# A change to a kernel

A Trainium2 kernel in raw Bass. Each change is traced through the code before it is run; then its result is given, and at the end why.

## The inputs

From the reference program:

~~~python
kernel_name = 'mk_hybrid_d2_jaxref_r8_6a91c1'
~~~

The reference program's inputs, by name, type and shape:

~~~text
L0_attn_a_x: float32 [16, 256, 128]
L0_attn_a_norm_attn_w: float32 [128]
L0_attn_a_Wq: float32 [128, 128]
L0_attn_a_Wk: float32 [128, 32]
L0_attn_a_Wv: float32 [128, 32]
L0_attn_a_Wo: float32 [128, 128]
L0_attn_a_qn_w: float32 [8]
L0_attn_a_kn_w: float32 [8]
L0_attn_a_ssm_norm_w: float32 [128]
L0_attn_a_Wx: float32 [128, 320]
L0_attn_a_Wdt: float32 [64, 128]
L0_attn_a_bdt: float32 [128]
L0_attn_a_A_log: float32 [128, 128]
L0_attn_a_Dp: float32 [128]
L0_attn_a_Wsel: float32 [128, 128]
L0_attn_a_bsel: float32 [128]
L0_attn_a_sel_gate: float32 [128]
L0_attn_a_Wimp: float32 [128, 128]
L0_attn_a_bimp: float32 [128]
L0_attn_a_Wg: float32 [128, 128]
L0_attn_a_bg: float32 [128]
L0_attn_a_Wout: float32 [128, 128]
L0_attn_a_norm_ffn_w: float32 [128]
L0_attn_a_W1: float32 [128, 1024]
L0_attn_a_W2: float32 [512, 128]
L0_attn_b_g_ln: float32 [128]
L0_attn_b_Wq: float32 [128, 128]
L0_attn_b_Wkv: float32 [128, 256]
L0_attn_b_Wo: float32 [128, 128]
L0_ffn_wqkv: float32 [2, 128, 1536]
L0_ffn_q_scale: float32 [2, 64]
L0_ffn_k_scale: float32 [2, 64]
L0_ffn_wo: float32 [2, 512, 128]
L0_ffn_ln_g: float32 [2, 128]
L0_ffn_ln_b: float32 [2, 128]
L0_ffn_w1: float32 [2, 128, 682]
L0_ffn_b1: float32 [2, 682]
L0_ffn_w2: float32 [2, 341, 128]
L0_ffn_b2: float32 [2, 128]
L1_attn_a_qkv_w: float32 [384, 128]
L1_attn_a_qkv_b: float32 [384]
L1_attn_a_proj_w: float32 [128, 128]
L1_attn_a_proj_b: float32 [128]
L1_attn_b_Wq: float32 [128, 128]
L1_attn_b_bq: float32 [128]
L1_attn_b_Wk: float32 [128, 128]
L1_attn_b_bk: float32 [128]
L1_attn_b_Wv: float32 [128, 128]
L1_attn_b_bv: float32 [128]
L1_attn_b_Wo: float32 [128, 128]
L1_attn_b_bo: float32 [128]
L1_attn_b_Wrf: float32 [1, 16, 8, 64]
L1_ffn_Wr: float32 [8, 128]
L1_ffn_br: float32 [8]
L1_ffn_W1: float32 [8, 512, 128]
L1_ffn_b1: float32 [8, 512]
L1_ffn_W2: float32 [8, 128, 512]
L1_ffn_b2: float32 [8, 128]
L1_ffn_gamma: float32 [128]
L1_ffn_beta: float32 [128]
~~~

## The kernel

This version passes the check below. Parts that the changes do not touch are left out, as marked.

~~~python
from contextlib import ExitStack
import numpy as np
import concourse.bass as bass
from concourse import mybir
F32 = mybir.dt.float32
BF16 = mybir.dt.bfloat16
U32 = mybir.dt.uint32
ACT = mybir.ActivationFunctionType
ALU = mybir.AluOpType
AX_X = mybir.AxisListType.X
BATCH, SEQ, DIM = 16, 256, 128
TOKENS = BATCH * SEQ
TILE = 512
TILES = TOKENS // TILE
HEADS, HEAD_DIM = 16, 8
# ... lines 16 to 18 left out
GELU_SET = "gelu_and_others"
SILU_SET = "silu_and_others"
SIGMOID_SET = "sigmoid_and_others"
class Steps:
    def __init__(self, k, role, steps, trips):
        self.sem, self.base = k.shared(role, len(steps) * (trips + 1))
# ... lines 25 to 27 left out
    def at(self, trip, step):
        return trip * self.count + (self.base + self.count + self.place[step] + 1)
    def before(self, trip, step):
        return trip * self.count + (self.base + self.place[step] + 1)
    def skip(self, eng, trip, *steps):
        eng.wait_ge(self.sem, self.at(trip, steps[0]) - 1)
        eng.sem_inc(self.sem, len(steps))
    def prime(self, eng):
        eng.sem_inc(self.sem, self.count)
class Count:
    def __init__(self, k, role, total):
        self.sem, self.base = k.shared(role, total)
    def at(self, n):
        return self.base + n
class Region:
    def __init__(self, tensor, columns):
        self.tensor, self.columns, self.used = tensor, columns, 0
# ... lines 45 to 47 left out
        at = self.used
# ... lines 49 to 57 left out
        self.table = None
# ... lines 59 to 69 left out
        sem, base = self.roles[role]
        self.roles[role][1] = base + total
        return sem, base
def tok(i, width, extra=0):
    return bass.ds(i * width + extra, width)
def copy_dram_stage(k, name, pairs):
    landed = [Count(k, f"landed{n}", 16) for n in range(len(pairs))]
    with k.nc.Block() as block:
        @block.sync
        def _(sp):
            for n, (dst, src) in enumerate(pairs):
# ... lines 81 to 87 stand in the diff
    act_order = [("sq", t) for t in range(ahead)]
    for t in tiles:
        pe_order += [("var", t)] + ([("center", t + ahead)] if center and t + ahead < TILES else [])
        act_order += [("ln", t), ("exp", t)] + ([("sq", t + ahead)] if t + ahead < TILES else [])
    biased = any(b is not None for _, _, b in outs)
    pe_s = Steps(k, "sums", [f"{s}{t}" for s, t in pe_order], 1)
    act_s = Steps(k, "roots", [f"{s}{t}" for s, t in act_order], 1)
    dve_s = Steps(k, "scaled", [f"{s}{t}" for t in tiles for s in (("z", "b") if biased else ("z",))], 1)
    k.arena.reset()
    sq = [k.arena.take(TILE) for _ in range(bufs)]
    rs = [k.arena.take(TILE) for _ in range(bufs)]
    pre = [k.arena.take(TILE) for _ in range(bufs)]
    cbank = [k.psum[:, u, :] for u in range(bufs)]
    vbank = [k.psum[:, bufs + u, :] for u in range(bufs)]
    def columns(ap, t):
        return ap[:, t * TILE:(t + 1) * TILE]
    with nc.Block() as block:
        @block.tensor
        def _(pe):
            pe_s.prime(pe)
            for what, t in pe_order:
                if what == "center":
                    if t >= bufs:
                        pe.wait_ge(dve_s.sem, dve_s.at(0, f"z{t - bufs}"))
                    pe.matmul(cbank[t % bufs], k.c["center"], columns(src, t), start=True, stop=True)\
                        .then_inc(pe_s.sem, 1)
                else:
                    pe.wait_ge(act_s.sem, act_s.at(0, f"sq{t}"))
                    if t >= bufs:
                        pe.wait_ge(act_s.sem, act_s.at(0, f"ln{t - bufs}"))
# ... lines 118 to 120 left out
        def _(act):
            act_s.prime(act)
            k.load_table(act, EXP_LN)
            for what, t in act_order:
                if what == "sq":
                    if center:
                        act.wait_ge(pe_s.sem, pe_s.at(0, f"center{t}"))
                    if t >= bufs:
                        act.wait_ge(pe_s.sem, pe_s.at(0, f"var{t - bufs}"))
                    act.activation(sq[t % bufs], cbank[t % bufs] if center else columns(src, t), ACT.Square)\
                        .then_inc(act_s.sem, 1)
                elif what == "ln":
                    act.wait_ge(pe_s.sem, pe_s.at(0, f"var{t}"))
                    if t >= bufs:
                        act.wait_ge(dve_s.sem, dve_s.at(0, f"z{t - bufs}"))
                    act.activation(rs[t % bufs], vbank[t % bufs], ACT.Ln, bias=k.c[eps]).then_inc(act_s.sem, 1)
                else:
                    act.wait_ge(act_s.sem, act_s.at(0, f"ln{t}"))
                    act.activation(rs[t % bufs], rs[t % bufs], ACT.Exp, scale=-0.5).then_inc(act_s.sem, 1)
        @block.vector
        def _(dve):
            dve_s.prime(dve)
            for t in tiles:
                dve.wait_ge(act_s.sem, act_s.at(0, f"exp{t}"))
                if biased and t >= bufs:
                    dve.wait_ge(dve_s.sem, dve_s.at(0, f"b{t - bufs}"))
                for dst, w, b in outs:
                    to = pre[t % bufs] if b is not None else columns(dst, t)
                    c = cbank[t % bufs] if center else columns(src, t)
                    if w is None:
                        last = dve.tensor_tensor(to, c, rs[t % bufs], ALU.mult)
                    else:
                        last = dve.scalar_tensor_tensor(out=to, in0=c, scalar=w, in1=rs[t % bufs],
                                                        op0=ALU.mult, op1=ALU.mult)
# ... lines 155 to 162 stand in the diff
    normed, rotary = qn is not None, rope is not None
    sides = ["q", "k"]
    pe_steps = ["q", "k", "v"]
    act_steps = ["copy"]
    dve_steps = ["vcopy"]
# ... lines 168 to 185 left out
    dve_s = Steps(k, "vectors", dve_steps, TILES)
# ... lines 187 to 198 left out
    dst = {"q": q, "k": kk}
    def two(ap):
        return ap.rearrange("p (b t) -> p b t", b=2)
    def both(table):
# ... lines 203 to 205 left out
    with nc.Block() as block:
        @block.tensor
        def _(pe):
            pe_s.prime(pe)
            with pe.Fori(0, TILES) as i:
                for s in sides:
                    r, step = bank_read(s)
                    pe.wait_ge(r.sem, r.before(i, step))
                    pe.matmul(bank[s], weight[s], src[:, tok(i, TILE)], start=True, stop=True).then_inc(pe_s.sem, 1)
                pe.wait_ge(act_s.sem, act_s.at(i, "copy"))
# ... lines 216 to 236 left out
        def _(act):
            act_s.prime(act)
            k.load_table(act, EXP_LN)
            with act.Fori(0, TILES) as i:
                act.wait_ge(pe_s.sem, pe_s.before(i, "v"))
                act.copy(zt, src[:, tok(i, TILE)]).then_inc(act_s.sem, 1)
                for s in sides:
# ... lines 244 to 251 left out
                    to = flat[s] if rotary else dst[s][:, tok(i, TILE)]
                    act.activation(to, bank[s], ACT.Identity, bias=bias[s] if bias[s] is not None else 0.0)\
                        .then_inc(act_s.sem, 1)
                if normed:
                    for s in sides:
                        act.wait_ge(pe_s.sem, pe_s.at(i, f"mean_{s}"))
                        act.wait_ge(dve_s.sem, dve_s.before(i, f"{'add' if rotary else 'nrm'}_{s}"))
                        act.activation(rs[s], bank[f"mean_{s}"], ACT.Ln, bias=k.c[eps]).then_inc(act_s.sem, 1)
# ... lines 260 to 262 left out
        def _(dve):
            dve_s.prime(dve)
            with dve.Fori(0, TILES) as i:
# ... lines 266 to 276 left out
                if rotary:
                    for s in sides:
# ... lines 279 to 282 left out
                        dve.tensor_tensor(two(rs[s]) if not normed else two(rs[s]), two(bank[f"rot_{s}"]),
                                          both(rope[2]), ALU.mult).then_inc(dve_s.sem, 1)
# ... lines 285 to 290 left out
            def _(pool):
                pool_s.prime(pool)
                with pool.Fori(0, TILES) as i:
                    for s in sides:
                        r, step = (dve_s, f"nrm_{s}") if normed else (act_s, f"id_{s}")
                        pool.wait_ge(r.sem, r.at(i, step))
                        pool.wait_ge(dve_s.sem, dve_s.before(i, f"add_{s}"))
                        pool.tensor_tensor(two(cosd[s]), two(flat[s]), both(rope[1]), ALU.mult)\
                            .then_inc(pool_s.sem, 1)
def attention_stage(k, name, q, kk, v, out, causal, scale, bv=None):
# ... lines 301 to 328 left out
    def rows(g):
# ... lines 330 to 332 left out
    with nc.Block() as block:
# ... lines 334 to 464 left out
            def trip(i, more, back):
                exponential(i, 0)
                if back:
                    reciprocal(i - 1)
                else:
                    act_s.skip(act, i, "ln", "recip")
                exponential(i, 1)
                shifts(i, 1)
                exponential(i, 2)
                if more:
                    shifts(i + 1, 0)
                exponential(i, 3)
# ... lines 477 to 485 left out
        def _(dve):
# ... lines 487 to 495 left out
            def reduce(b, n):
# ... lines 497 to 503 left out
                to = mx[jj][:, c, 64 * a:64 * a + 64].rearrange("p (u r) -> p u r", u=2)[:, :, 2 * jj:2 * jj + 2]
                dve.tensor_reduce(to, mbank[:, :, :, 0:keys], AX_X, ALU.max).then_inc(dve_m.sem, 1)
            def heads_out(b):
                dve.wait_ge(act_s.sem, act_s.at(b + 1, "recip"))
                to = out[:, bass.ds(b * SEQ, SEQ)]
                dve.tensor_tensor(to, obank[:, 0:SEQ], recip, ALU.mult).then_inc(dve_o.sem, 1)
                if bv is not None:
                    dve.wait_ge(dve_o.sem, dve_o.at(b, "out"))
                    dve.tensor_scalar(to, to, bv, None, ALU.add).then_inc(dve_o.sem, 1)
# ... lines 513 to 524 left out
        def _(pool):
# ... lines 526 to 530 left out
            with pool.Fori(0, BATCH // 2) as ii:
                for par in range(2):
# ... lines 533 to 539 left out
                    for j in range(4):
                        to = vm[par][:, :, j, :].rearrange("p c (g j d) -> p c g j d", g=4, j=4)
# ... lines 542 to 545 left out
def output_stage(k, name, parts, add_to, dst, factor=None, bias=None):
    nc = k.nc
    pe_s = Steps(k, "products", ["m0", "m1"], TILES // 2)
    dve_s = Steps(k, "added", ["a0", "a1"], TILES // 2)
    with nc.Block() as block:
        @block.tensor
        def _(pe):
            pe_s.prime(pe)
            with pe.Fori(0, TILES // 2) as i:
                for u in range(2):
                    pe.wait_ge(dve_s.sem, dve_s.before(i, f"a{u}"))
                    for n, (w, src, off) in enumerate(parts):
                        last = pe.matmul(k.psum[:, u, :], w, src[:, bass.ds(i * (2 * TILE) + (u * TILE + off), TILE)],
                                         start=(n == 0), stop=(n == len(parts) - 1))
                    last.then_inc(pe_s.sem, 1)
        @block.vector
        def _(dve):
            dve_s.prime(dve)
            with dve.Fori(0, TILES // 2) as i:
                for u in range(2):
                    cols = bass.ds(i * (2 * TILE) + u * TILE, TILE)
                    dve.wait_ge(pe_s.sem, pe_s.at(i, f"m{u}"))
                    dve.scalar_tensor_tensor(out=dst[:, cols], in0=k.psum[:, u, :],
# ... lines 569 to 575 stand in the diff
    for n in tiles:
        pe_steps += [f"act{n}", f"lin{n}"]
        act_steps += [f"f{n}"]
# ... lines 579 to 585 stand in the diff
    abank = [k.psum[:, n, :] for n in range(3)]
    lbank = [k.psum[:, 3 + n, :] for n in range(3)]
    obank = k.psum[:, 6, :]
    N = len(widths)
    def earlier(steps, i, prefix, n, back):
        return steps.at(i, f"{prefix}{n - back}") if n >= back else steps.before(i, f"{prefix}{n - back + N}")
    with nc.Block() as block:
        @block.tensor
        def _(pe):
            pe_s.prime(pe)
            with pe.Fori(0, TILES) as i:
                for n, w in enumerate(widths):
                    at = sum(widths[:n])
                    back = 3 if n >= 3 else None
                    last_user = max(m for m in tiles if m % 3 == n % 3)
                    pe.wait_ge(dve_s.sem, dve_s.at(i, f"h{n - 3}") if back else dve_s.before(i, f"h{last_user}"))
# ... lines 602 to 605 left out
                pe.wait_ge(dve_s.sem, dve_s.before(i, "sum"))
# ... lines 607 to 612 left out
        def _(act):
            act_s.prime(act)
            k.load_table(act, table)
            with act.Fori(0, TILES) as i:
                for n, w in enumerate(widths):
                    act.wait_ge(pe_s.sem, pe_s.at(i, f"act{n}"))
                    if n >= 2:
                        act.wait_ge(dve_s.sem, dve_s.at(i, f"h{n - 2}"))
                    else:
                        act.wait_ge(dve_s.sem, dve_s.before(i, f"h{max(m for m in tiles if m % 2 == n % 2)}"))
                    b = b_act[0:w, n:n + 1] if b_act is not None else 0.0
                    act.activation(gate[n % 2][0:w, :], abank[n % 3][0:w, :], func, bias=b).then_inc(act_s.sem, 1)
        @block.vector
# ... lines 626 to 631 stand in the diff
                    dve.wait_ge(act_s.sem, act_s.at(i, f"f{n}"))
                    b = b_lin[0:w, n:n + 1] if b_lin is not None else 1.0
                    dve.scalar_tensor_tensor(out=hid[n][0:w, :], in0=lbank[n % 3][0:w, :], scalar=b,
                                             in1=gate[n % 2][0:w, :],
# ... lines 636 to 654 stand in the diff
    us, trips = range(4), TILES // 4
    pe_s = Steps(k, "logits", [f"logits{u}" for u in us], trips)
    act_s = Steps(k, "tokens", [f"copy{u}" for u in us], trips)
    dve_s = Steps(k, "kept", [f"lg{u}" for u in us], trips)
# ... lines 659 to 661 left out
    with nc.Block() as block:
        @block.tensor
        def _(pe):
            pe_s.prime(pe)
            with pe.Fori(0, trips) as i:
                for u in us:
                    pe.wait_ge(act_s.sem, act_s.at(i, f"copy{u}"))
                    pe.wait_ge(dve_s.sem, dve_s.before(i, f"lg{u}"))
                    for j in range(4):
                        pe.matmul(lbank[u][:, j, :], zt[u][:, j * 128:(j + 1) * 128], w["wr"], start=True, stop=False)
                        last = pe.matmul(lbank[u][:, j, :], k.c["ones"][0:1, :], w["br"][0:1, :], start=False,
                                         stop=True)
                    last.then_inc(pe_s.sem, 1)
        @block.scalar
        def _(act):
            act_s.prime(act)
            with act.Fori(0, trips) as i:
                for u in us:
                    act.wait_ge(pe_s.sem, pe_s.before(i, f"logits{u}"))
                    act.copy(zt[u], z[:, bass.ds(i * (4 * TILE) + u * TILE, TILE)]).then_inc(act_s.sem, 1)
        @block.vector
        def _(dve):
            dve_s.prime(dve)
            with dve.Fori(0, trips) as i:
                for u in us:
                    dve.wait_ge(pe_s.sem, pe_s.at(i, f"logits{u}"))
                    dve.tensor_copy(lg[:, bass.ds(i * 16 + u * 4, 4), :], lbank[u]).then_inc(dve_s.sem, 1)
# ... lines 689 to 702 left out
    with nc.Block() as block:
        @block.vector
        def _(dve):
# ... lines 706 to 723 left out
            dve.tensor_scalar(den, ex, 1.0, None, ALU.add).then_inc(chain.sem, 1)
# ... lines 725 to 732 left out
            dve.tensor_tensor(R, first, second, ALU.add).then_inc(chain.sem, 1)
# ... lines 734 to 737 left out
        def _(act):
            k.load_table(act, EXP_LN)
            act.wait_ge(chain.sem, chain.at(12))
            act.activation(ex, diff, ACT.Exp).then_inc(weighed.sem, 1)
        @block.tensor
        def _(pe):
            pe.wait_ge(chain.sem, chain.at(18))
            for b in range(8):
                for j in range(4):
                    last = pe.transpose(k.psum[0:EXPERTS, b, j * 128:(j + 1) * 128], R[:, 4 * b + j, :], k.c["ident"])
                last.then_inc(turned.sem, 1)
def experts_stage(k, name, z, w, R, RT, out):
    nc = k.nc
    ex, quads = range(EXPERTS), range(4)
    pe_steps, act_steps, dve_steps = [], ["zcopy", "rtcopy"], []
# ... lines 753 to 759 left out
    dve_s = Steps(k, "weighed", dve_steps, TILES)
# ... lines 761 to 773 left out
    with nc.Block() as block:
# ... lines 775 to 825 left out
        def _(act):
            act_s.prime(act)
            def trip(i, first):
                act.wait_ge(pe_s.sem, pe_s.before(i, f"h{EXPERTS - 1}_3"))
                act.copy(zt, z[:, tok(i, TILE)]).then_inc(act_s.sem, 1)
                act.copy(rt4[0:EXPERTS, :], RT[0:EXPERTS, tok(i, TILE)]).then_inc(act_s.sem, 1)
                for e in ex:
# ... lines 833 to 845 left out
                    else:
                        act.wait_ge(pe_s.sem, pe_s.at(i, "turn"))
                        act.copy(out[:, bass.ds(i * TILE - TILE, TILE)], turn).then_inc(act_s.sem, 1)
                    act.wait_ge(dve_s.sem, dve_s.before(i, f"a{EXPERTS - 1}"))
                    act.copy(r4, R[:, bass.ds(i * 4, 4), :]).then_inc(act_s.sem, 1)
                    act.wait_ge(pe_s.sem, pe_s.at(i, "base"))
                    act.wait_ge(pe_s.sem, pe_s.at(i, "turn"))
                    act.copy(acc, base).then_inc(act_s.sem, 1)
# ... lines 854 to 859 left out
        def _(dve):
            dve_s.prime(dve)
            with dve.Fori(0, TILES) as i:
                for e in ex:
# ... lines 864 to 868 left out
                    for j in quads:
                        last = dve.scalar_tensor_tensor(out=part(acc, j), in0=part(obank[e % 2], j),
                                                        scalar=r4[:, j, e:e + 1], in1=part(acc, j),
                                                        op0=ALU.mult, op1=ALU.add)
                    last.then_inc(dve_s.sem, 1)
def l1_ffn(k, name, w):
    norm_stage(k, f"{name}_ln", k.X, [(k.Z, None, None)], True, "eps5")
    k.arena.reset()
    R = k.arena.take(32 * EXPERTS).rearrange("p (t e) -> p t e", e=EXPERTS)
    RT = k.Y
# ... lines 879 to 886 stand in the diff
    groups["l1_ffn"] = {
        "w1": w1.transpose(2, 0, 1), "w2": w2.transpose(2, 0, 1).reshape(4, 128, EXPERTS, 128).transpose(1, 2, 0, 3),
        "b1": i[A + "b1"].reshape(EXPERTS, 4, 128).transpose(2, 0, 1), "b2": i[A + "b2"], "wr": i[A + "Wr"].T,
        "br": i[A + "br"].reshape(1, -1), "gamma": column(i[A + "gamma"]), "beta": column(i[A + "beta"])}
    groups["l0_ffn"] = l0_ffn_group(i)
    groups["l1_attn_b"] = l1_attn_b_group(i)
    groups["l0_attn_a"], groups["ssm_scan"] = l0_attn_a_groups(i)
# ... lines 894 to 915 stand in the diff
    pe_v = Steps(k, "values_in", ["v"], BATCH)
    pe_m = Steps(k, "maxima", [f"{s}{f}" for f in groups for s in ("m", "t")], BATCH)
# ... lines 918 to 924 left out
    dve_f = Steps(k, "rotated", ["cp1", "cp3", "cos0", "cos1", "clip", "cos2", "cos3"] + [f"qk{f}" for f in groups],
                  BATCH)
    dve_r = Steps(k, "row_maxima", [f"r{f}" for f in groups], BATCH)
# ... lines 928 to 933 stand in the diff
    def pairs(ap, n):
        return ap.rearrange("p (n t) -> p n t", n=n)
# ... lines 936 to 938 left out
    half = [take(TILE) for _ in groups]
# ... lines 940 to 942 left out
    qk = [pairs(k.Z[:, n * 2048:(n + 1) * 2048], 8) for n in range(2)]
# ... lines 944 to 958 left out
    def rows(g):
# ... lines 960 to 962 left out
        def _(dve):
            dve.memset(mx, 0.0).then_inc(cleared.sem, 1)
            for m, (scale, partner) in enumerate(((w["qs"], w["qp"]), (w["ks"], w["kp"]))):
                cols = slice(m * SEQ, (m + 1) * SEQ)
                dve.tensor_scalar(cos_w[:, cols], tables["cos"][:, cols], scale, None, ALU.mult)\
                    .then_inc(cleared.sem, 1)
                dve.tensor_scalar(sin_w[:, cols], tables["sin"][:, cols], partner, None, ALU.mult)\
                    .then_inc(cleared.sem, 1)
            dve.wait_ge(cleared.sem, cleared.at(5))
    with nc.Block() as block:
        @block.tensor
        def _(pe):
# ... lines 975 to 994 left out
            def spread_norms(b, n, first=False):
                if n == 0:
                    pe.wait_ge(act_f.sem, act_f.at(b, "exp"))
                    if not first:
                        pe.wait_ge(dve_y.sem, dve_y.before(b - 1, "sum"))
# ... lines 1000 to 1012 left out
            def maxima(b, f):
                pe.wait_ge(pool_f.sem, pool_f.at(b, f"low{f}"))
# ... lines 1015 to 1049 left out
            def values(b, par, f):
# ... lines 1051 to 1054 left out
                to = obank[f % 2]
# ... lines 1056 to 1124 left out
            mix(BATCH - 1, lambda: pe.wait_ge(dve_y.sem, dve_y.at(BATCH - 2, "sum")))
        @block.scalar
        def _(act):
# ... lines 1128 to 1130 left out
            def copy_raw(b, g, first=False):
# ... lines 1132 to 1135 left out
                act.copy(raw[g], bank[0]).then_inc(act_f.sem, 1)
# ... lines 1137 to 1147 left out
            def tokens(b, par):
                act.wait_ge(pe_v.sem, pe_v.before(b, "v"))
                act.copy(hb[par], src[:, tok(b, SEQ)]).then_inc(act_f.sem, 1)
# ... lines 1151 to 1214 left out
        def _(dve):
# ... lines 1216 to 1234 left out
            def unit_vectors(b, par, g):
                dve.wait_ge(pe_f.sem, pe_f.at(b, f"norm{g // 2}"))
                dve.wait_ge(pool_f.sem, pool_f.at(b, f"add{g}"))
                dve.tensor_tensor(qk[par][:, 2 * g:2 * g + 2, :].rearrange("p f t -> p (f t)"), bank[g % 2], rope[g],
                                  ALU.mult).then_inc(dve_f.sem, 1)
            def reduce(b, f):
                dve.wait_ge(pe_m.sem, pe_m.at(b, f"m{f}"))
                for c, cols in ((0, slice(0, 128)), (1, slice(128, 320))):
                    to = mx[:, c, :].rearrange("p (r n) -> p r n", r=2)[:, :, f:f + 1]
# ... lines 1244 to 1250 left out
            def add(b):
                dve.wait_ge(pe_w.sem, pe_w.at(b, "wo"))
                dve.tensor_tensor(y[:, tok(b, SEQ)], bank[1][:, 0:SEQ], y[:, tok(b, SEQ)], ALU.add)\
                    .then_inc(dve_y.sem, 1)
# ... lines 1255 to 1290 left out
            with dve.Fori(0, BATCH // 2 - 1) as ii:
                for par in (1, 0):
                    trip(ii * 2 + (2 - par), par, True, True)
            trip(BATCH - 1, 1, False, True)
            normalize(BATCH - 1, 3)
            add(BATCH - 1)
# ... lines 1297 to 1302 stand in the diff
                pool.wait_ge(pool_f.sem, pool_f.at(b, f"sin{g}"))
                pool.wait_ge(dve_f.sem, dve_f.at(b, f"cos{g}"))
                pool.tensor_tensor(rope[g], rope[g], half[g], ALU.add).then_inc(pool_f.sem, 1)
            def low(b, par, g):
                pool.wait_ge(dve_f.sem, dve_f.at(b, f"qk{g}"))
                pool.wait_ge(pe_m.sem, pe_m.before(b, f"m{g}"))
# ... lines 1309 to 1322 stand in the diff
                for g in groups:
                    if g % 2:
                        sp.wait_ge(dve_f.sem, dve_f.at(b, f"cp{g}"))
                    else:
                        sp.wait_ge(act_f.sem, act_f.at(b, f"cp{g}"))
                    sp.wait_ge(pool_f.sem, pool_f.before(b, f"add{g}"))
# ... lines 1329 to 1348 stand in the diff
    g = {}
    for layer in range(2):
        w1, b1, w2 = i[A + "w1"][layer], i[A + "b1"][layer], i[A + "w2"][layer]
        hid = w2.shape[0]
        def rows(a):
# ... lines 1354 to 1364 left out
        g[f"qs{layer}"] = column(np.tile(i[A + "q_scale"][layer], 2))
        g[f"ks{layer}"] = column(np.tile(i[A + "k_scale"][layer], 2))
# ... lines 1367 to 1380 left out
    def table(a):
# ... lines 1382 to 1395 left out
def random_feature_stage(k, name, z, w, out):
# ... lines 1397 to 1403 left out
    dve_s = Steps(k, "vectors", ["h2", "mk0", "v", "mk1", "mks", "mk", "sums", "m1", "diag", "eps", "s2", "m", "sk0",
                                 "sk1", "mq0", "sq0", "ctx", "mq1", "sq1"], trips)
# ... lines 1406 to 1425 left out
    own = w["own_head"].rearrange("p (h d) -> p h d", h=2)[:, :, HEAD_DIM]
# ... lines 1427 to 1434 left out
    def rows(g):
# ... lines 1436 to 1442 left out
        def _(pe):
            pe.matmul(vbank[:, 0:128], k.c["ones"][0:1, :], w["bv"][0:1, :], start=True, stop=True)\
                .then_inc(biased.sem, 1)
        @block.vector
        def _(dve):
            for buf, value in fills:
                dve.memset(buf, value).then_inc(filled.sem, 1)
            dve.wait_ge(biased.sem, biased.at(1))
            dve.tensor_copy(bv, vbank[:, 0:128]).then_inc(filled.sem, 1)
            dve.wait_ge(filled.sem, filled.at(len(fills) + 1))
    with nc.Block() as block:
        @block.tensor
        def _(pe):
# ... lines 1456 to 1467 left out
            with pe.Fori(0, trips) as i:
                pe.wait_ge(act_s.sem, act_s.before(i, "k2"))
                pe.wait_ge(dve_s.sem, dve_s.before(i, "m"))
                pe.matmul(bank[0][:, 0:SEQ], w["wq"], z[:, tok(i, SEQ)], start=True, stop=True).then_inc(pe_s.sem, 1)
# ... lines 1472 to 1475 left out
                pe.wait_ge(act_s.sem, act_s.at(i, "copy"))
# ... lines 1477 to 1524 left out
        def _(act):
# ... lines 1526 to 1533 left out
            with act.Fori(0, trips) as i:
                query_features(i, 0)
                act.wait_ge(pe_s.sem, pe_s.before(i, "v"))
                act.copy(zt, z[:, tok(i, SEQ)]).then_inc(act_s.sem, 1)
# ... lines 1538 to 1543 left out
                for c in range(2):
                    act.wait_ge(pe_s.sem, pe_s.at(i, f"t{c}"))
                    act.wait_ge(pe_s.sem, pe_s.before(i, "o"))
                    act.copy(pT[:, c, :, :].rearrange("p (n a) t -> p n (a t)", n=2), logits(c)).then_inc(act_s.sem, 1)
                act.wait_ge(pe_s.sem, pe_s.at(i, "nt"))
                act.wait_ge(pe_s.sem, pe_s.before(i, "n"))
                act.copy(nts, ntbank).then_inc(act_s.sem, 1)
                act.wait_ge(pe_s.sem, pe_s.at(i, "n"))
                act.wait_ge(dve_s.sem, dve_s.at(i, "sums"))
                for h in range(2):
                    half, cols = slice(64 * h, 64 * h + 64), slice(8 * h, 8 * h + 8)
# ... lines 1555 to 1601 left out
                dve.wait_ge(dve_s.sem, dve_s.at(i, "eps"))
# ... lines 1603 to 1624 left out
def l1_attn_b_group(i):
# ... lines 1626 to 1630 left out
    half = np.arange(128) // 64
# ... lines 1632 to 1638 left out
GROUP_D, GROUPS, PARTS = 32, 64, 3
TERMS = ((0, 0), (0, 1), (0, 2), (1, 0), (1, 1), (1, 2), (2, 0), (2, 1))
class Line:
    def __init__(self, k, role, per, trips):
        self.sem, self.base = k.shared(role, per * (trips + 1))
        self.per = per
    def at(self, trip, n):
        return trip * self.per + (self.base + self.per + n + 1)
    def prime(self, eng):
        eng.sem_inc(self.sem, self.per)
class Landed:
    def __init__(self, k, role, dmas, trips):
        self.sem, self.base = k.shared(role, 16 * dmas * trips)
        self.each = 16 * dmas
    def at(self, trip):
        return trip * self.each + (self.base + self.each)
def decay_rows_stage(k, name, cst):
    looked = Count(k, "decay_exp", 1)
    chain = Count(k, "decay_rows", 8)
    at = k.arena.used
    rows, marks = cst["a_rows"], cst["row_part"]
    low = [k.arena.take_bf16(1024) for _ in range(PARTS)]
    with k.nc.Block() as block:
        @block.scalar
        def _(act):
            k.load_table(act, EXP_LN)
            act.activation(rows, rows, ACT.Exp).then_inc(looked.sem, 1)
# ... lines 1666 to 1681 left out
def ssm_gates_stage(k, name, xn, w, cst, selected, B, C, U):
# ... lines 1683 to 1685 left out
    dve_s = Steps(k, "gated", ["x2", "b", "c", "u"], TILES)
# ... lines 1687 to 1693 left out
        def _(dve):
            dve.tensor_tensor(sel_bias, w["bsel"], w["sel_gate"], ALU.mult).then_inc(ready.sem, 1)
            dve.wait_ge(ready.sem, ready.at(1))
    with nc.Block() as block:
        @block.tensor
        def _(pe):
            pe_s.prime(pe)
            with pe.Fori(0, TILES) as i:
                x = xn[:, tok(i, TILE)]
                pe.wait_ge(act_s.sem, act_s.before(i, "sel"))
                pe.matmul(bank[0], w["wsel"], x, start=True, stop=True).then_inc(pe_s.sem, 1)
                pe.wait_ge(dve_s.sem, dve_s.before(i, "c"))
                pe.matmul(bank[1], w["wx"][:, 64:192], x, start=True, stop=True).then_inc(pe_s.sem, 1)
                pe.matmul(bank[2], w["wx"][:, 192:320], x, start=True, stop=True).then_inc(pe_s.sem, 1)
                pe.wait_ge(dve_s.sem, dve_s.at(i, "x2"))
                pe.wait_ge(act_s.sem, act_s.before(i, "gate"))
                pe.matmul(bank[3], w["wimp"], x2, start=True, stop=True).then_inc(pe_s.sem, 1)
                pe.matmul(bank[4], w["wg"], x2, start=True, stop=True).then_inc(pe_s.sem, 1)
# ... lines 1712 to 1726 left out
        def _(pool):
            shape = [128, 16, 128]
            feature = cst["row_feature"].unsqueeze(2).to_broadcast(shape)
            for n in range(8):
                rows = cst["a_rows"][:, n * 128:(n + 1) * 128].unsqueeze(1).to_broadcast(shape)
                to = selected[n // 2][:, n % 2 * 2048:n % 2 * 2048 + 2048].rearrange("p (j n) -> p j n", j=16)
                pool.tensor_tensor(to, rows, feature, ALU.mult)
# ... lines 1734 to 1757 left out
    at = k.arena.used
# ... lines 1759 to 1855 left out
        def _(sp):
            sp.dma_start(k.scratch["b"], B).then_inc(whole[0].sem, 16)
            sp.dma_start(k.scratch["c"], C).then_inc(whole[1].sem, 16)
            for i in range(TILES):
                for n in range(PARTS):
                    sp.wait_ge(d_split.sem, d_split.at(5 * i + 2 * n + 1))
                    sp.dma_start(k.scratch[f"d{n}"][:, cols(i)], d_low[i % 2][n]).then_inc(sent[i % 2].sem, 16)
                    sp.wait_ge(u_cast.sem, u_cast.at(3 * i + n + 1))
                    sp.dma_start(k.scratch[f"u{n}"][:, cols(i)], u_low[i % 2][n]).then_inc(sent[i % 2].sem, 16)
            for n in range(2):
                sp.wait_ge(sent[n].sem, sent[n].at(96 * (TILES // 2)))
                sp.wait_ge(whole[n].sem, whole[n].at(16))
    k.arena.used = at
def scan_stage(k, name, xh, w, cst, selected, out, big):
# ... lines 1870 to 1896 left out
        def _(dve):
            dve.tensor_scalar(diag, k.c["ident"], w["dp"], None, ALU.mult).then_inc(ready.sem, 1)
            dve.memset(readers, 0.0).then_inc(ready.sem, 1)
            for u in range(2):
                dve.memset(decay_bank[u], 0.0).then_inc(ready.sem, 1)
            dve.wait_ge(ready.sem, ready.at(4))
    with nc.Block() as block:
        @block.tensor
        def _(pe):
# ... lines 1906 to 1928 left out
            def read_out(t, par, part):
# ... lines 1930 to 1934 left out
                half = part // 2
                for r in range(part % 2 * 4, part % 2 * 4 + 4):
                    for c in range(4):
                        first, own = half * 128 + 32 * c + 4 * r, (half * 4 + c) * 288 + r * 32
# ... lines 1939 to 1943 left out
            def turn(t, par, dg):
                rows = slice(GROUP_D * dg, GROUP_D * dg + GROUP_D)
                own = sums.rearrange("p (h d q) -> p h d q", h=2, q=4)
# ... lines 1947 to 1955 left out
            def trip(t, dg, before, first=False, last=False):
                for n in range(16):
                    par, m = n // units, n % units
                    decays(t, dg, n)
                    if not last or n < 14:
                        inputs(t, n + 2)
                    if first and par == 0:
                        continue
                    if 2 <= m < 6:
                        read_out(t, par, m - 2)
                    if m == 7:
                        turn(t, par, dg if par else before)
# ... lines 1968 to 1979 left out
        def _(act):
# ... lines 1981 to 1987 left out
            def copy_inputs(t, n):
                act.wait_ge(spread_u.sem, spread_u.at(t, n))
                act.wait_ge(fed.sem, fed.at(t, n - 2))
                act.copy(us[n % 2], line(u_bank)).then_inc(copied.sem, 1)
            def fill(t, par):
                act.wait_ge(c_in[1 - par].sem, c_in[1 - par].at(t if par else t - 1))
                act.wait_ge(read.sem, read.at(t, par - 2))
                act.copy(diagonal, Cs[1 - par].rearrange("p (c r q) -> p c r q", r=8, q=4)).then_inc(filled.sem, 1)
            def take_sums(t, par):
                act.wait_ge(read.sem, read.at(t, par - 1))
                act.wait_ge(turned.sem, turned.at(t, par - 2))
                act.copy(sums, sum_bank).then_inc(taken.sem, 1)
            def put_sums(t, par, dg, at):
                rows = slice(GROUP_D * dg, GROUP_D * dg + GROUP_D)
                act.wait_ge(turned.sem, turned.at(t, par - 2))
                act.copy(out[rows, at], out_bank[rows, :]).then_inc(put.sem, 1)
            def trip(t, before, first=False, last=False):
                for n in range(16):
                    par, m = n // units, n % units
                    decay(t, n)
                    if not last or n < 14:
                        copy_inputs(t, n + 2)
                    if m == 0 and not (first and par == 0):
                        fill(t, par)
                    if m == 1 and not first:
                        put_sums(t, par, *before(par))
                    if m == 6 and not (first and par == 0):
                        take_sums(t, par)
# ... lines 2016 to 2028 left out
        def _(dve):
            scanned.prime(dve)
            with dve.Fori(0, trips) as t:
                for n in range(16):
                    own = h[n // units][:, n % units * 1024:n % units * 1024 + 1024]
                    dve.wait_ge(fed.sem, fed.at(t, n))
                    dve.wait_ge(decayed.sem, decayed.at(t, n))
                    dve.tensor_tensor_scan(own, line(decay_bank[n % 2]), own, 0.0, ALU.mult, ALU.add)\
                        .then_inc(scanned.sem, 1)
        @block.gpsimd
        def _(pool):
            fed.prime(pool)
            with pool.Fori(0, trips) as t:
                for n in range(16):
                    par, m = n // units, n % units
                    if m == 0:
                        pool.wait_ge(b_in[par].sem, b_in[par].at(t))
                        pool.wait_ge(read.sem, read.at(t, par - 2))
                    pool.wait_ge(copied.sem, copied.at(t, n))
                    pool.tensor_tensor(four(h[par][:, m * 1024:m * 1024 + 1024]), four(us[n % 2]),
                                       Bs[par].unsqueeze(1).to_broadcast([128, 4, SEQ]), ALU.mult)\
                        .then_inc(fed.sem, 1)
        @block.sync
        def _(sp):
# ... lines 2053 to 2057 left out
            for g in range(GROUPS):
                t, par, dg, b = g // 2, g % 2, g // 16, g % 16
                rows, cols = slice(GROUP_D * dg, GROUP_D * dg + GROUP_D), slice(b * SEQ, b * SEQ + SEQ)
# ... lines 2061 to 2080 left out
def l0_attn_a(k, name, w, weights):
# ... lines 2082 to 2092 left out
    region.take(sum(n for _, n in k.layouts["ssm_scan"].values()))
# ... lines 2094 to 2096 left out
    ssm_gates_stage(k, f"{name}_gates", k.H, w, cst, selected, B, C, U)
    k.arena.used = kept
    ssm_delta_stage(k, f"{name}_delta", k.H, w, B, C, U)
    k.arena.reset()
    scan_stage(k, f"{name}_scan", k.Z, w, cst, selected, k.H, region)
    weights.big_done()
    again = Count(k, "x_again", 16)
    with k.nc.Block() as block:
        @block.sync
        def _(sp):
# ... lines 2107 to 2119 stand in the diff
    def repeated(m):
        return m.reshape(128, 4, 8)[:, heads].reshape(128, 128)
    w1 = i[A + "W1"]
    g = {"wq": i[A + "Wq"], "wk": repeated(i[A + "Wk"]), "wv": repeated(i[A + "Wv"]), "wo": i[A + "Wo"],
         "wx": i[A + "Wx"], "wdt": i[A + "Wdt"], "wsel": i[A + "Wsel"],
         "wimp": i[A + "Wimp"], "wg": i[A + "Wg"], "wout": i[A + "Wout"], "w_act": w1[:, 0:512],
         "w_lin": w1[:, 512:], "w_out": i[A + "W2"].reshape(4, 128, 128).transpose(1, 0, 2)}
# ... lines 2127 to 2135 left out
    own, part = np.zeros((8, 16, 3), f), np.array([p for _, p in TERMS])
    own[np.arange(8), :, part] = -1
    scan = {"pick": bf16_pairs(pick.reshape(128, -1)),
            "a_rows": np.tile(i[A + "A_log"].reshape(8, 16, 128).transpose(1, 0, 2).reshape(16, 1024), (8, 1)),
            "row_part": own.reshape(128, 3), "row_feature": np.tile(np.eye(16, dtype=f), (8, 1))}
# ... lines 2141 to 2145 left out
        def _(dve):
            for ap, value in fills:
                dve.memset(ap, value).then_inc(filled.sem, 1)
            dve.wait_ge(filled.sem, filled.at(len(fills)))
def views(tensor, layout):
    return {name: tensor[:, at:at + n] for name, (at, n) in layout.items()}
def softmax_attention(k, name, src, wq, wk, wv, causal, bv=None, **project):
# ... lines 2153 to 2161 left out
        k.X = k.sb("X", [128, TOKENS])
        k.Z = k.sb("Z", [128, TOKENS])
        k.Y_padded = k.sb("Y", [128, SEQ + TOKENS])
        k.Y = k.Y_padded[:, SEQ:SEQ + TOKENS]
        k.H = k.sb("H", [128, TOKENS + SEQ])
# ... lines 2167 to 2207 left out
            def _(sp):
                sp.dma_start(part, self.arrays[which]).then_inc(landed.sem, 16)
# ... lines 2210 to 2216 left out
                def _(sp):
                    sp.wait_ge(landed.sem, landed.at(16))
# ... lines 2219 to 2282 left out
def rotation(width, pairs):
    f, feature = np.float32, np.arange(128)
    r = np.zeros((128, 128), f)
    for m in feature:
# ... lines 2287 to 2289 left out
        else:
            half = width // 2
# ... lines 2292 to 2297 left out
    layout, at, cols = {}, 0, []
# ... lines 2299 to 2309 left out
def kernel(**inputs):
# ... lines 2311 to 2315 left out
    A = "L0_attn_b_"
    groups["attn_b"] = {"wq": i[A + "Wq"], "wk": i[A + "Wkv"][:, 0:128], "wv": i[A + "Wkv"][:, 128:256],
                        "wo": i[A + "Wo"], "g": column(i[A + "g_ln"])}
    A = "L1_attn_a_"
# ... lines 2320 to 2335 left out
~~~

## The check

Each version is built for the chip and then run in the instruction-level simulator with its race detector on. The run must end, and the outputs must be finite and agree with the reference within bounds. A version can fail by a data race, a semaphore race, a deadlock, NaN or inf, wrong values, a read of memory that it has not written, or a refusal by the build. The simulator fills memory that was never written with NaN and refuses most reads of bytes that still belong to an earlier tile. The race detector takes semaphore waits and drains, with what follows from them, as order. Queue order serves between TensorE's matmuls and transposes, except in the row-tile case below; on another engine it does not order a compute instruction's write after an earlier compute instruction's read, whatever the distance. It also counts as data races, when nothing orders them, two engines on one PSUM bank and 32-partition quadrant, reads included; two matmuls from different row tiles of one tiling mode into one bank and quadrant; and two Pool instructions in which different Q7 cores both read or both write the same 16 partitions, the cores being counted from each operand's start partition. A wait on an engine's compute instruction covers its earlier compute instructions. Most reads of SBUF or PSUM bytes last written under another tensor's name are refused, padding included.

## Change 1, to the kernel above

~~~diff
--- before.py
+++ after.py
@@ -81,7 +81,13 @@
                 sp.dma_start(dst, src).then_inc(landed[n].sem, 16)
             for n in range(len(pairs)):
                 sp.wait_ge(landed[n].sem, landed[n].at(16))
-def norm_stage(k, name, src, outs, center, eps):
+def shifted_parts(dst, src, at, width):
+    def per_batch(ap, rows):
+        return ap[rows, bass.ds(at, width)].rearrange("p (b t) -> p b t", t=SEQ)
+    low, high = slice(0, 64), slice(64, 128)
+    return [(dst[low, bass.ds(at, width)], src[low, bass.ds(at, width)]),
+            (per_batch(dst, high)[:, :, 1:SEQ], per_batch(src, high)[:, :, 0:SEQ - 1])]
+def norm_stage(k, name, src, outs, center, eps, add_to=None, shifted=None):
     nc = k.nc
     tiles, ahead, bufs = range(TILES), 3, 4
     pe_order = [("center", t) for t in range(ahead)] if center else []
@@ -155,8 +161,21 @@
                 last.then_inc(dve_s.sem, 1)
                 if biased:
                     dve.wait_ge(dve_s.sem, dve_s.at(0, f"z{t}"))
-                    dve.tensor_scalar(columns(outs[0][0], t), pre[t % bufs], outs[0][2], None, ALU.add)\
-                        .then_inc(dve_s.sem, 1)
+                    if add_to is None:
+                        last = dve.tensor_scalar(columns(outs[0][0], t), pre[t % bufs], outs[0][2], None, ALU.add)
+                    else:
+                        last = dve.scalar_tensor_tensor(out=columns(outs[0][0], t), in0=pre[t % bufs],
+                                                        scalar=outs[0][2], in1=columns(add_to, t), op0=ALU.add,
+                                                        op1=ALU.add)
+                    last.then_inc(dve_s.sem, 1)
+        if shifted is not None:
+            @block.gpsimd
+            def _(pool):
+                pool.memset(shifted[64:128, 0:TOKENS].rearrange("p (b t) -> p b t", t=SEQ)[:, :, 0:1], 0.0)
+                for t in tiles:
+                    pool.wait_ge(dve_s.sem, dve_s.at(0, f"z{t}"))
+                    for to, own in shifted_parts(shifted, outs[0][0], t * TILE, TILE):
+                        pool.tensor_copy(to, own)
 def project_stage(k, name, src, wq, wk, wv, q, kk, v, bq=None, bk=None, qn=None, kn=None, rope=None, eps=None,
                   bv_row=None):
     nc = k.nc
@@ -569,7 +588,8 @@
                                              scalar=bias if bias is not None else float(factor or 1.0),
                                              in1=add_to[:, cols], op0=ALU.add if bias is not None else ALU.mult,
                                              op1=ALU.add).then_inc(dve_s.sem, 1)
-def gated_mlp_stage(k, name, src, widths, w_lin, w_act, b_lin, b_act, w_out, func, table, add_to, dst, b_out):
+def gated_mlp_stage(k, name, src, widths, w_lin, w_act, b_lin, b_act, w_out, func, table, add_to, dst, b_out,
+                    shifted=None):
     nc = k.nc
     tiles = range(len(widths))
     pe_steps, act_steps, dve_steps = [], [], []
@@ -579,7 +599,7 @@
         dve_steps += [f"h{n}"]
     pe_s = Steps(k, "products", pe_steps + ["out"], TILES)
     act_s = Steps(k, "gates", act_steps, TILES)
-    dve_s = Steps(k, "hidden", dve_steps + ["sum"], TILES)
+    dve_s = Steps(k, "hidden", ["both"] + dve_steps + ["sum"], TILES)
     k.arena.reset()
     gate = [k.arena.take(TILE) for _ in range(2)]
     hid = [k.arena.take(TILE) for _ in tiles]
@@ -626,6 +646,11 @@
         def _(dve):
             dve_s.prime(dve)
             with dve.Fori(0, TILES) as i:
+                if dst is add_to:
+                    dve_s.skip(dve, i, "both")
+                else:
+                    dve.tensor_tensor(dst[:, tok(i, TILE)], dst[:, tok(i, TILE)], add_to[:, tok(i, TILE)], ALU.add)\
+                        .then_inc(dve_s.sem, 1)
                 for n, w in enumerate(widths):
                     dve.wait_ge(pe_s.sem, pe_s.at(i, f"lin{n}"))
                     dve.wait_ge(pe_s.sem, pe_s.before(i, "out"))
@@ -636,19 +661,18 @@
                                              op0=ALU.add if b_lin is not None else ALU.mult,
                                              op1=ALU.mult).then_inc(dve_s.sem, 1)
                 dve.wait_ge(pe_s.sem, pe_s.at(i, "out"))
+                dve.wait_ge(dve_s.sem, dve_s.at(i, "both"))
                 dve.scalar_tensor_tensor(out=dst[:, tok(i, TILE)], in0=obank,
-                                         scalar=b_out if b_out is not None else 1.0, in1=add_to[:, tok(i, TILE)],
+                                         scalar=b_out if b_out is not None else 1.0, in1=dst[:, tok(i, TILE)],
                                          op0=ALU.add if b_out is not None else ALU.mult, op1=ALU.add)\
                     .then_inc(dve_s.sem, 1)
-def add_stage(k, name, src, dst):
-    half = TOKENS * 5 // 8
-    with k.nc.Block() as block:
-        @block.vector
-        def _(dve):
-            dve.tensor_tensor(dst[:, 0:half], dst[:, 0:half], src[:, 0:half], ALU.add)
-        @block.gpsimd
-        def _(pool):
-            pool.tensor_tensor(dst[:, half:TOKENS], dst[:, half:TOKENS], src[:, half:TOKENS], ALU.add)
+        if shifted is not None:
+            @block.gpsimd
+            def _(pool):
+                for i in range(TILES):
+                    pool.wait_ge(dve_s.sem, dve_s.at(i, "sum"))
+                    for to, own in shifted_parts(shifted, dst, i * TILE, TILE):
+                        pool.tensor_copy(to, own)
 EXPERTS, HIDDEN = 8, 512
 def router_stage(k, name, z, w, R, RT):
     nc = k.nc
@@ -879,8 +903,7 @@
     router_stage(k, f"{name}_router", k.Z, w, R, RT)
     k.arena.used = 32 * EXPERTS
     experts_stage(k, f"{name}_experts", k.Z, w, R, RT, k.H)
-    norm_stage(k, f"{name}_last", k.H, [(k.Z, w["gamma"], w["beta"])], True, "eps5")
-    add_stage(k, f"{name}_add", k.Z, k.X)
+    norm_stage(k, f"{name}_last", k.H, [(k.X, w["gamma"], w["beta"])], True, "eps5", add_to=k.X)
 def more_groups(groups, i):
     A = "L1_ffn_"
     w1, w2 = i[A + "W1"], i[A + "W2"]
@@ -894,22 +917,7 @@
 WHEADS, WDIM = 8, 64
 TINY = 1e-24
 TINY_SCALE = 2.0 ** 20
-def shift_stage(k, name, src, dst):
-    def per_batch(ap):
-        return ap.rearrange("p (b t) -> p b t", t=SEQ)
-    with k.nc.Block() as block:
-        @block.vector
-        def _(dve):
-            dve.memset(per_batch(dst[64:128, 0:TOKENS])[:, :, 0:1], 0.0)
-            dve.tensor_copy(per_batch(dst[64:128, 0:TOKENS])[:, :, 1:SEQ],
-                            per_batch(src[64:128, 0:TOKENS])[:, :, 0:SEQ - 1])
-        @block.scalar
-        def _(act):
-            act.copy(dst[0:64, 0:TOKENS // 2], src[0:64, 0:TOKENS // 2])
-        @block.gpsimd
-        def _(pool):
-            pool.tensor_copy(dst[0:64, TOKENS // 2:TOKENS], src[0:64, TOKENS // 2:TOKENS])
-def window_attention_stage(k, name, src, y, w, tables):
+def window_attention_stage(k, name, src, y, w, tables, shifted):
     nc = k.nc
     groups = range(4)
     pe_f = Steps(k, "projected", ["g0", "g1", "g2", "g3", "ss", "norm0", "norm1"], BATCH)
@@ -928,6 +936,7 @@
     dve_n = Steps(k, "normalized", [f"n{f}" for f in groups], BATCH)
     dve_y = Steps(k, "added", ["sum"], BATCH)
     pool_f = Steps(k, "sides", [f"{s}{f}" for f in groups for s in ("sin", "add")] + [f"low{f}" for f in groups], BATCH)
+    pool_h = Steps(k, "shifted", ["low", "high"], BATCH)
     swapped = [Count(k, f"swapped{g}", 64 * BATCH) for g in groups]
     k.arena.reset()
     take = k.arena.take
@@ -1297,6 +1306,7 @@
         @block.gpsimd
         def _(pool):
             pool_f.prime(pool)
+            pool_h.prime(pool)
             def rotary(b, g):
                 pool.wait_ge(swapped[g].sem, swapped[g].at(b * 64 + 64))
                 pool.tensor_tensor(half[g], half[g], sin_w, ALU.mult).then_inc(pool_f.sem, 1)
@@ -1309,14 +1319,27 @@
                 pool.tensor_tensor(qkb[:, 2 * g:2 * g + 2, :].rearrange("p f t -> p (f t)"),
                                    qk[par][:, 2 * g:2 * g + 2, :].rearrange("p f t -> p (f t)"),
                                    ones[:, 0:1].to_broadcast([128, TILE]), ALU.mult).then_inc(pool_f.sem, 1)
-            def trip(b, par):
+            def shift_sum(b):
+                pool.wait_ge(dve_y.sem, dve_y.at(b, "sum"))
+                for to, own in shifted_parts(shifted, y, b * SEQ, SEQ):
+                    pool.tensor_copy(to, own).then_inc(pool_h.sem, 1)
+            def trip(b, par, back):
                 for g in groups:
                     rotary(b, g)
+                if back:
+                    pool.wait_ge(pool_f.sem, pool_f.at(b, "add3"))
+                    shift_sum(b - 2)
+                    pool.wait_ge(pool_h.sem, pool_h.at(b - 2, "high"))
                 for g in groups:
                     low(b, par, g)
-            with pool.Fori(0, BATCH // 2) as ii:
+            for par in range(2):
+                trip(par, par, False)
+            with pool.Fori(1, BATCH // 2) as ii:
                 for par in range(2):
-                    trip(ii * 2 + par, par)
+                    trip(ii * 2 + par, par, True)
+            pool.wait_ge(pool_f.sem, pool_f.at(BATCH - 1, "low3"))
+            shift_sum(BATCH - 2)
+            shift_sum(BATCH - 1)
         @block.sync
         def _(sp):
             for b in range(BATCH):
@@ -1329,20 +1352,18 @@
                     for n in range(4):
                         sp.dma_start(half[g][rows(n), :], raw[g][rows(n ^ 1), :]).then_inc(swapped[g].sem, 16)
 def l0_ffn(k, name, w):
-    norm_stage(k, f"{name}_ln", k.X, [(k.Y, None, None)], True, "eps5")
+    norm_stage(k, f"{name}_ln", k.X, [(k.Y, None, None)], True, "eps5", shifted=k.H)
     k.c64 = {n: w[n] for n in ("head_sum", "head_spread", "half_ln")}
     k.cb64 = {n: w[n].bitcast(BF16) for n in ("band_qk", "band_kq")}
     tables = {n: w[n] for n in ("sin", "cos")}
     for layer in range(2):
         s = f"{name}_{layer}"
         lw = {n[:-1]: a for n, a in w.items() if n.endswith(str(layer))}
-        shift_stage(k, f"{s}_shift1", k.Y, k.H)
-        window_attention_stage(k, f"{s}_attn", k.H, k.Y, lw, tables)
-        shift_stage(k, f"{s}_shift2", k.Y, k.H)
+        window_attention_stage(k, f"{s}_attn", k.H, k.Y, lw, tables, k.H)
         norm_stage(k, f"{s}_norm", k.H, [(k.Z, lw["lg"], lw["lb"])], True, "eps5")
         gated_mlp_stage(k, f"{s}_mlp", k.Z, [128, 128, 85], lw["w_lin"], lw["w_act"], lw["b_lin"], lw["b_act"],
-                        lw["w_out"], ACT.Gelu, GELU_SET, k.Y, k.Y, lw["b_out"])
-    add_stage(k, f"{name}_add", k.Y, k.X)
+                        lw["w_out"], ACT.Gelu, GELU_SET, k.Y, k.X if layer else k.Y, lw["b_out"],
+                        shifted=None if layer else k.H)
 def l0_ffn_group(i):
     A = "L0_ffn_"
     f = np.float32
@@ -2107,13 +2128,12 @@
             sp.dma_start(k.X[:, :], k.x_in).then_inc(again.sem, 16)
     output_stage(k, f"{name}_so", [(w["wout"], k.H, 0)], k.Y, k.Y, factor=0.5)
     norm_stage(k, f"{name}_rms3", k.Y, [(k.H, w["norm_ffn"], None)], False, "eps6")
-    gated_mlp_stage(k, f"{name}_mlp", k.H, [128] * 4, w["w_lin"], w["w_act"], None, None, w["w_out"], ACT.Silu,
-                    SILU_SET, k.Y, k.Y, None)
     with k.nc.Block() as block:
         @block.sync
         def _(sp):
             sp.wait_ge(again.sem, again.at(16))
-    add_stage(k, f"{name}_add", k.Y, k.X)
+    gated_mlp_stage(k, f"{name}_mlp", k.H, [128] * 4, w["w_lin"], w["w_act"], None, None, w["w_out"], ACT.Silu,
+                    SILU_SET, k.Y, k.X, None)
 def l0_attn_a_groups(i):
     A, f = "L0_attn_a_", np.float32
     heads = np.repeat(np.arange(4), 4)
~~~

### Trace

1. Hunks in order.
 - `shifted_parts` is new: a pair of (to, own) views, partitions 0-63 unshifted and 64-127 one column later within each batch of 256.
 - `norm_stage` gains `add_to` (bias step becomes a three-operand add) and `shifted` (a Pool block: one memset, two copies per tile).
 - `gated_mlp_stage` gains the step "both" in `dve_s`, reads `dst` instead of `add_to` in the last add, and has an optional Pool block. `add_stage` goes.
 - `l1_ffn` writes X directly. `shift_stage` goes.
 - `window_attention_stage` gains `pool_h` and `shift_sum`, and its Pool loop is split into trips 0, 1 and a loop from 1.
 - `l0_ffn` drops both shift stages and the add. `l0_attn_a` moves the wait for `again` before the MLP.

2. Coverage of H in the first norm. `pool.memset(shifted[64:128, 0:TOKENS]...[:, :, 0:1], 0.0)` writes column 0 of all 16 batches in the upper half. For t=0 the copies write H[0:64, 0:512] and, in the upper half, columns 1-255 and 257-511, from Y columns 0-254 and 256-510. For t=7 they reach column 4095. Everything in H[:, 0:4096] is written before the attention reads it. The tile of 512 splits as b=2, t=256, so no batch crosses a tile.

3. Is Y ready at each copy? The Pool engine waits `dve_s.at(0, f"z{t}")`. The call's bias is None, so z writes `columns(dst, t)`, which is Y, and `last.then_inc` sits on that instruction. The source columns t*512 to t*512+511 all lie within tile t. The order holds.

4. Pool against Pool in that block. The memset and the high copy start at partition 64; the low copy starts at 0. Counted from the start partition, cores 0-3 serve 64-127 in the first two and 0-63 in the low copy. No 16-partition group is written by two different cores, and none is read by two. The memset and copy columns are disjoint too.

5. Does the zero column survive, now that it is set once? Later writers of H in `l0_ffn` are `shift_sum` and the MLP's Pool block, both through `shifted_parts`, whose upper destination is `[:, :, 1:SEQ]`. The norm between writes Z. Column 0 stays 0.0 for both layers.

6. `add_to` in the norm: for `l1_ffn`, X = (pre + beta) + X. `in0` is pre in SBUF, `in1` is X, the scalar is a column; all start at partition 0, and no PSUM operand is involved. `dve.wait_ge(dve_s.sem, dve_s.at(0, f"z{t}"))` precedes it, so pre has landed. H is the source of that stage and X is otherwise untouched there. The value equals the old Z followed by X += Z.

7. The step "both". With three widths the count is 5: both, h0, h1, h2, sum. When `dst is add_to` (layer 0, both k.Y, one attribute object), `skip` waits `at(i, "both") - 1`. For i=0 that is base+5, met by `prime`; for i=1 it is base+10, which is sum of trip 0. Then one `sem_inc`, reaching base+6 and base+11. The wait keeps the sequencer's increment from overtaking an unfinished vector add. Totals are 5 + 5*8 = 45 = 5*(8+1), so the base for the next user agrees.

8. When dst is X (layer 1, and the gated MLP of `l0_attn_a`): X += Y by `tensor_tensor`, incrementing. Later `dve.wait_ge(dve_s.sem, dve_s.at(i, "both"))` precedes the read of X as `in1`, so the read after write on the Vector engine has a semaphore. X + Y + mlp is the old sum with other rounding. Do the other waits still land? PE's waits are by name through `at` and `before`; h0 at trip 0 is base+7, and "both" always precedes it in queue order. Nothing shifts out of place.

9. X in `l0_attn_a`: the DMA into X is waited by SP for 16 in its own Block before the MLP, whose "both" is the first access. That move is required and present.

10. The MLP's Pool block in layer 0 waits `dve_s.at(i, "sum")` and copies Y tile i into H. The stage reads Z and Y, not H, so no reader of H competes. The Y tile is written once only, by that sum. In layer 1 it is None, and nothing later in `l0_ffn` reads H.

11. `shift_sum(b)` in the attention. It writes H batch b while the stage reads H as `src`. Printed readers include `act.copy(hb[par], src[:, tok(b, SEQ)])`. It waits `dve_y.at(b, "sum")`, which follows `pe_w.at(b, "wo")`. PE's projections of batch b come earlier in PE's stream, and hb feeds the values that wo consumes; lines 975-994 and 1051-1124, with the exact waits, are left out. Other batches use other columns, so look-ahead reads do not collide.

12. Can the Pool wait close a cycle? Trip b waits for sum of b-2 after rotary(b) and before low(b). PE's `spread_norms(b, 0)` waits `dve_y.before(b - 1, "sum")`, that is sum of b-2. norm0 precedes `unit_vectors`, whose qk increment `low(b)` waits on. So sum(b-2) already had to finish before low(b). The new wait adds no new dependency for low. rotary(b+1) was behind low(b) before. No cycle.

13. Pool cores in that loop. rotary and low use 128 partitions, so cores 4-7 own 64-127 there, while the high copy uses cores 0-3 there. Trip 2: `pool_f.at(2, "add3")` completes rotary(2) and all earlier Pool work, low(1) included. shift_sum(0) follows, then `pool_h.at(0, "high")` before low(2). Trip 15 shifts batch 13 the same way. At the end `low3` of 15 is waited before shifts 14 and 15. Both sides are fenced; low and high copies use disjoint partition groups.

14. `pool_h` counts: shifts 0-13 in trips 2-15, then 14 and 15, gives 16*2 = 32, plus prime 2 = 34 = 2*(16+1). Layer 1 begins from an exact base. Is the semaphore budget enough for one more role? Lines 59-69, which allocate, are left out; there are the 256 on the core, of which some are reserved, and one is added.

15. Legality: Pool touches only SBUF here; views are at most three dims, stepping within partitions. `bass.ds` with a loop value is already the form used for y. The final Pool copies carry no increment in the norm and MLP blocks, so the next stage's read of H rests on the Block's end; its code is not printed.

16. Weighing: no fault is established. The riskiest new access is `shift_sum` overwriting H under the running attention, closed by `pool.wait_ge(dve_y.sem, dve_y.at(b, "sum"))`, with the Pool core overlap next, closed by the add3, high and low3 waits. Residual doubt is a data race through unseen waits or the Block's end. The forecast is a pass.

Verdict before the run: it passes the check (chance of passing: 80 in 100).

### Result

The version passed the check. It also gave the right result on a Trainium2 chip.

## Why change 1 passed

A near version failed with a data race:

~~~text
RaceCondition: Serialization hazard (Pool instruction with Q7 core 4 reading SBUF partitions 64-79 then Pool instruction with Q7 core 0 reading SBUF partitions 64-79): the earlier instruction is Pool instruction #725 and engine Pool is only synchronized with Pool instructions through #724 when the current instruction issues; two Q7 cores both reading, or both writing, the same 16 SBUF partitions at the same time can corrupt data and hang the Pool engine (seen on trn2 hardware). Make the Pool engine wait for the earlier instruction's completion before it issues the current one.
Earlier instruction:
[cut]
~~~

From that version to this one:

~~~diff
--- before.py
+++ after.py
@@ -937,4 +937,5 @@
     dve_y = Steps(k, "added", ["sum"], BATCH)
     pool_f = Steps(k, "sides", [f"{s}{f}" for f in groups for s in ("sin", "add")] + [f"low{f}" for f in groups], BATCH)
+    pool_h = Steps(k, "shifted", ["low", "high"], BATCH)
     swapped = [Count(k, f"swapped{g}", 64 * BATCH) for g in groups]
     k.arena.reset()
@@ -1306,4 +1307,5 @@
         def _(pool):
             pool_f.prime(pool)
+            pool_h.prime(pool)
             def rotary(b, g):
                 pool.wait_ge(swapped[g].sem, swapped[g].at(b * 64 + 64))
@@ -1321,10 +1323,12 @@
                 pool.wait_ge(dve_y.sem, dve_y.at(b, "sum"))
                 for to, own in shifted_parts(shifted, y, b * SEQ, SEQ):
-                    pool.tensor_copy(to, own)
+                    pool.tensor_copy(to, own).then_inc(pool_h.sem, 1)
             def trip(b, par, back):
                 for g in groups:
                     rotary(b, g)
                 if back:
+                    pool.wait_ge(pool_f.sem, pool_f.at(b, "add3"))
                     shift_sum(b - 2)
+                    pool.wait_ge(pool_h.sem, pool_h.at(b - 2, "high"))
                 for g in groups:
                     low(b, par, g)
@@ -1334,4 +1338,5 @@
                 for par in range(2):
                     trip(ii * 2 + par, par, True)
+            pool.wait_ge(pool_f.sem, pool_f.at(BATCH - 1, "low3"))
             shift_sum(BATCH - 2)
             shift_sum(BATCH - 1)
~~~

The new `shift_sum` puts Pool copies that start at partition 64 among Pool work on all 128 partitions. The settled rule counts Q7 cores from the operand's start, so partitions 64-79 are core 4's in `rotary` and `low` but core 0's in the high copy. Pool queue order does not separate the cores; the GPSIMD skill page says consecutive Pool instructions are no barrier between them.

Three waits keep it right. `pool_f.at(b, "add3")` finishes `rotary(b)` and earlier Pool work before the copies. `pool_h.at(b - 2, "high")` finishes the copies before `low(b)`. `pool_f.at(BATCH - 1, "low3")` does the same before the last two shifts.

The near version lacks these waits and the `pool_h` increments. Its message names core 4 reading 64-79 in #725, then core 0 reading 64-79, with Pool synchronized only through #724. The pair is not named by code line; likely it is the `add` of `rotary` for g=3 followed by the high copy of `shift_sum`. Its wait on `dve_y` orders Y's data but does not cover #725. The other two places were not singled out by that run.

The trace in hindsight. The forecast was right. Step 13 decided it: cores 4-7 against cores 0-3 on partitions 64-127, with the add3, high and low3 waits on the two sides. Recounted: step 7's base+5, base+10 and 45 and step 14's 34 agree with the code. Step 8's base+7 holds for three widths, as in layer 1; with the four widths of `l0_attn_a` h0 at trip 0 is base+8, which changes nothing, since the waits go by name. Step 11 rested on left-out PE waits, step 14 on unseen semaphore allocation, and steps 9 and 15 on the Block's end, which is not printed. The pass settles these doubts for this program in the simulator, and the chip run gave the right result. Step 16 ranked the overwrite of H above the Pool core overlap, though the near run failed on the overlap.

To carry over. When Pool copies starting at partition 64 are interleaved with 128-partition Pool instructions, count the Q7 cores from each operand's start and look for a completion wait on both sides; a wait on another engine's data may not cover the last Pool instruction.
